# A change to a kernel

A Trainium2 kernel in raw Bass. Each change is traced through the code before it is run; then its result is given, and at the end why.

## The kernel

This version passes the check below. Parts that the changes do not touch are left out, as marked.

~~~python
from contextlib import ExitStack
import concourse.bass as bass
from concourse import mybir
ALU = mybir.AluOpType
ACT = mybir.ActivationFunctionType
F32 = mybir.dt.float32
I32 = mybir.dt.int32
U32 = mybir.dt.uint32
X = mybir.AxisListType.X
P = 128
EPS = 1e-5
NEG = -1e30
PAD = -3e38
STAGES = 9
RING = 3
GROUP = 6
PER_STEP = 3
EXPERTS_PER_STEP = 2
def decoder_layer_program(nc, x, ctx, q_mask, Wq, Wk, Wv, Wo, bo, gamma, beta, Ws, W, w, xb, Wcw, bcw,
                          Wcb, bcb, gate_w, gate_b, w1, b1, w2, b2, wg, bg, w3, b3, out):
    B, L, D = x.shape
    T = ctx.shape[1]
    E, _, FF = w1.shape
    C = L // P
    FC = FF // P
    STEPS = E // EXPERTS_PER_STEP
    FIRST = T - STEPS * PER_STEP * GROUP
    Q4 = 4
    QT = -(-T // Q4)
    QW = P // Q4
    TP = Q4 * QT
    GROUPS = 1 + STEPS * PER_STEP
    assert D == P and L == C * P and 0 < FIRST <= GROUP and T % Q4 == 1 and QT <= QW
    LN = {}
    for kind in [(k, b) for b in range(B) for k in ("in", "attn", "x")] + [("ffn", b) for b in range(B)]:
        LN[kind] = len(LN)
    XB, WX, WCW, WCB = 3 * E * FC, 3 * E * FC + 1, 3 * E * FC + 2, 3 * E * FC + 3
    NROWS = 3 * E * FC + 4
    with ExitStack() as stack:
        def sb(name, shape, dt=F32):
            return stack.enter_context(nc.sbuf_tensor(name, shape, dt))
        def sem(name):
            return stack.enter_context(nc.semaphore(name))
        bank = [stack.enter_context(nc.psum_tensor(f"bank{i}", [P, 512], F32)) for i in range(8)]
        x_sb = sb("x_sb", [P, B * C, D])
        ctx_sb = sb("ctx_sb", [T, B, D])
        mask_i = sb("mask_i", [P, B, T], I32)
        wqkvo = sb("wqkvo", [P, 4, D])
# ... lines 49 to 62 left out
        cols = sb("cols", [P, NROWS])
        ctxT = sb("ctxT", [P, B * T])
        WvT = sb("WvT", [P, P])
        WvWo = sb("WvWo", [P, P])
        txtT = sb("txtT", [P, B * T])
# ... lines 68 to 88 left out
        AT = sb("AT", [P, B, P])
        Cm = sb("Cm", [P, B, P])
        res = sb("res", [P, B, C, D])
        nrm = sb("nrm", [P, B, C, D])
        x1 = sb("x1", [P, B, C, D])
        h1 = sb("h1", [P, B, C, D])
        h1T = sb("h1T", [P, B, L])
        FT = sb("FT", [P, B, L])
        pre = sb("pre", [P, RING, GROUP, L])
        tanh_out = sb("tanh_out", [P, RING, GROUP, L])
        rhoT = sb("rhoT", [P, L])
        rho = sb("rho", [P, C, Q4, QT])
        rmax = sb("rmax", [P, C])
        att = sb("att", [P, 3, C, TP])
        sums = sb("sums", [P, 3, C])
        rden = sb("rden", [P, C])
# ... lines 105 to 125 left out
        attn_w_in, ctx_in, rows_in, ln_rows_in, xw_in, small_in = (
            sem(n) for n in ("attn_w_in", "ctx_in", "rows_in", "ln_rows_in", "xw_in", "small_in"))
        expert_w_in = [sem(f"expert_w_in{h}") for h in range(EXPERTS_PER_STEP)]
        out_stored = sem("out_stored")
        zeroed, ident_ready, consts_ready, rstd_ready, pool_rows = (
# ... lines 131 to 133 left out
        v = {n: sem("v_" + n) for n in (
            "cols", "WvT", "WvWo", "txt", "h0", "neg_kmax", "neg_qmax", "kE", "AT", "C", "h1", "added",
            "exp_in", "wsbs_pre", "h2", "dtop", "we", "weT", "z", "acc", "acc_start")}
        a = {n: sem("a_" + n) for n in (
            "h0T", "kexp", "qexp", "qET", "h1T", "FT", "rhoT", "tanh", "att", "wsbs", "h2T", "etop", "x2b", "silu")}
        t = {n: sem("t_" + n) for n in (
            "cols", "WvWo", "txt", "h0T", "q", "k", "kE", "qET", "AT", "C", "out", "h1T", "FT", "rhoT",
            "rho", "h2T", "gate", "weT", "b3", "x12", "g", "y")}
        block = stack.enter_context(nc.Block())
        def text_group(b, step, j):
            if step is None:
                return b * T, FIRST, 0, GROUPS * b
            return b * T + FIRST + (step * PER_STEP + j) * GROUP, GROUP, (1 + j) % RING, \
                GROUPS * b + 1 + step * PER_STEP + j
        def positive(value):
            return not (isinstance(value, int) and value <= 0)
        attention_banks = [bank[0:4], bank[4:7] + [bank[3]]]
        end_bank = [bank[6], bank[7]]
        def expert_no(b, step, j):
            return E * b + step * EXPERTS_PER_STEP + j
        @block.sync
        def _(sp):
# ... lines 156 to 158 left out
            for i, m in enumerate((Wq, Wk, Wv, Wo)):
                sp.dma_start(wqkvo[:, i, :], m).then_inc(attn_w_in, 16)
            for i, m in enumerate((bo, gamma, beta)):
                sp.dma_start(ln_rows[:, i, :], m.rearrange("(o d) -> o d", o=1).broadcast_to([P, D]))\
# ... lines 163 to 165 left out
            def load_expert(e, h):
# ... lines 167 to 170 left out
                sp.dma_start(w3_sb[:, h, :, :], w3[e].rearrange("(k p) f -> p k f", p=P))\
                    .then_inc(expert_w_in[h], 16)
            for h in range(EXPERTS_PER_STEP):
                load_expert(h, h)
            for b in range(B):
                with sp.Fori(1 if b == 0 else 0, STEPS) as step:
                    for h in range(EXPERTS_PER_STEP):
                        sp.wait_ge(t["y"], expert_no(b, step, h) - 1)
                        load_expert(step * EXPERTS_PER_STEP + h, h)
                sp.wait_ge(v["acc"], E * (b + 1))
                sp.dma_start(out[b].rearrange("(c p) d -> p c d", p=P), acc[:, b, :, :])\
                    .then_inc(out_stored, 16)
            sp.wait_ge(out_stored, 16 * B)
        @block.gpsimd
        def _(pool):
            nc.gpsimd.memset(ident[:], 0.0).then_inc(zeroed, 1)
# ... lines 187 to 216 left out
        def _(act):
# ... lines 218 to 225 left out
            act.dma_start(rows[WCB:WCB + 1, :], Wcb).then_inc(rows_in, 16)
            act.dma_start(ctx_sb[:], ctx.rearrange("b t d -> t b d")).then_inc(ctx_in, 16)
            act.dma_start(mask_i[:], q_mask.rearrange("(o b) t -> o b t", o=1).broadcast_to([P, B, T]))\
                .then_inc(small_in, 16)
            act.dma_start(small[:, 0:E], gate_b.rearrange("(o e) -> o e", o=1).broadcast_to([P, E]))\
                .then_inc(small_in, 16)
            act.dma_start(small[:, E:E + 1], bcw.rearrange("(o e) -> o e", o=1).broadcast_to([P, 1]))\
                .then_inc(small_in, 16)
            act.dma_start(small[:, E + 1:E + 2], bcb.rearrange("(o e) -> o e", o=1).broadcast_to([P, 1]))\
                .then_inc(small_in, 16)
            act.dma_start(gate_sb[:], gate_w).then_inc(small_in, 16)
            act.dma_start(b3_sb[:], b3).then_inc(small_in, 16)
            def attention(b, stage):
                A, Q, K, M = attention_banks[b]
                if stage == 1:
                    act.wait_ge(t["h0T"], b + 1)
                    nc.scalar.copy(h0T[:, b, :], A[:, :]).then_inc(a["h0T"], 1)
                if stage == 2:
                    act.wait_ge(t["k"], b + 1)
                    act.wait_ge(v["neg_kmax"], b + 1)
                    nc.scalar.activation(kET[:, b, :], K[:, :], ACT.Exp, bias=neg_kmax[:, b:b + 1],
                                         accum_out=ksum[:, b:b + 1]).then_inc(a["kexp"], 1)
                    act.wait_ge(v["neg_qmax"], b + 1)
                    for c in range(C):
                        nc.scalar.activation(qE[:, b, c, :], Q[:, c * P:(c + 1) * P], ACT.Exp,
                                             bias=neg_qmax[:, b, c:c + 1],
                                             accum_out=qsum[:, b, c:c + 1]).then_inc(a["qexp"], 1)
                if stage == 3:
                    act.wait_ge(t["qET"], b + 1)
                    nc.scalar.copy(qET[:, b, :], Q[:, :]).then_inc(a["qET"], 1)
                if stage == 8:
                    act.wait_ge(t["h1T"], b + 1)
                    nc.scalar.copy(h1T[:, b, :], M[:, :]).then_inc(a["h1T"], 1)
                    act.wait_ge(t["FT"], b + 1)
                    nc.scalar.activation(FT[:, b, :], A[:, :], ACT.Identity, bias=cols[:, XB:XB + 1])\
                        .then_inc(a["FT"], 1)
            def tanh_group(b, step, j):
                _, n, slot, g = text_group(b, step, j)
                act.wait_ge(v["added"], g + 1)
                used = g if step is None else g - RING + 1
                if not (isinstance(used, int) and used <= 0):
                    act.wait_ge(t["rho"], used)
                nc.scalar.activation(tanh_out[:, slot, 0:n, :], pre[:, slot, 0:n, :], ACT.Tanh)\
                    .then_inc(a["tanh"], 1)
            def cross_end(b, stage):
                if stage == 0:
                    act.wait_ge(t["rho"], GROUPS * (b + 1))
                    nc.scalar.copy(rhoT[:], bank[7][:, :]).then_inc(a["rhoT"], 1)
                if stage == 1:
                    act.wait_ge(v["exp_in"], b + 1)
                    nc.scalar.activation(att[:, 0, :, :], rho[:].rearrange("p c q i -> p c (q i)"),
                                         ACT.Exp).then_inc(a["att"], 1)
                    act.wait_ge(v["wsbs_pre"], b + 1)
                    nc.scalar.activation(wsbs[:, 0, :], wsbs_pre[:, 0, :], ACT.Tanh, bias=small[:, E:E + 1])
                    nc.scalar.activation(wsbs[:, 1, :], wsbs_pre[:, 1, :], ACT.Tanh,
                                         bias=small[:, E + 1:E + 2]).then_inc(a["wsbs"], 1)
                if stage == 3:
                    act.wait_ge(t["h2T"], b + 1)
                    nc.scalar.copy(h2T[:, b, :], end_bank[b][:, :]).then_inc(a["h2T"], 1)
                if stage == 4:
                    act.wait_ge(v["dtop"], b + 1)
                    nc.scalar.activation(etop[:], dtop[:], ACT.Exp).then_inc(a["etop"], 1)
            def gate_half(b, step, h):
                n = expert_no(b, step, h)
                for c in range(FC):
                    act.wait_ge(t["x12"], FC * n + c + 1)
                    if positive(FC * (n - 1) + c + 1):
                        act.wait_ge(v["z"], FC * (n - 1) + c + 1)
                    e = step * EXPERTS_PER_STEP + h
                    nc.scalar.activation(x2b[:, c, :], bank[2 * c + 1][:, :], ACT.Identity,
                                         bias=cols[:, bass.ds(E * FC + FC * e + c, 1)]).then_inc(a["x2b"], 1)
            def silu_half(b, step, h):
                n = expert_no(b, step, h)
                e = step * EXPERTS_PER_STEP + h
                for c in range(FC):
                    act.wait_ge(t["g"], FC * n + c + 1)
                    nc.scalar.activation(s[:, c, :], bank[4 + c][:, :], ACT.Silu,
                                         bias=cols[:, bass.ds(2 * E * FC + FC * e + c, 1)])\
                        .then_inc(a["silu"], 1)
            def experts(b, step, groups=0):
                for h in range(EXPERTS_PER_STEP):
                    gate_half(b, step, h)
                    if groups:
                        tanh_group(b + 1, step + 1, h)
                    silu_half(b, step, h)
                for j in range(EXPERTS_PER_STEP, groups):
                    tanh_group(b + 1, step + 1, j)
            act.wait_ge(v["cols"], 1)
            act.wait_ge(small_in, 16 * 6)
            for stage in range(STAGES):
                attention(0, stage)
            for g in range(GROUPS):
                tanh_group(0, *((g - 1) // PER_STEP, (g - 1) % PER_STEP) if g else (None, 0))
                attention(1, g)
            tanh_group(1, None, 0)
            cross_end(0, 0)
            tanh_group(1, 0, 0)
            cross_end(0, 1)
            tanh_group(1, 0, 1)
            cross_end(0, 3)
            cross_end(0, 4)
            tanh_group(1, 0, 2)
            experts(0, 0, PER_STEP)
            with act.Fori(1, STEPS - 1) as step:
                experts(0, step, PER_STEP)
            gate_half(0, STEPS - 1, 0)
            silu_half(0, STEPS - 1, 0)
            cross_end(1, 0)
            gate_half(0, STEPS - 1, 1)
            cross_end(1, 1)
            silu_half(0, STEPS - 1, 1)
            cross_end(1, 3)
            gate_half(1, 0, 0)
            silu_half(1, 0, 0)
            cross_end(1, 4)
            gate_half(1, 0, 1)
            silu_half(1, 0, 1)
            with act.Fori(1, STEPS) as step:
                experts(1, step)
        @block.tensor
        def _(pe):
            def transposed(out_ap, in_ap, k):
                return nc.tensor.transpose(out_ap, in_ap, ident[0:k, 0:k])
            def attention(b, stage):
                A, Q, K, M = attention_banks[b]
                if stage == 1:
                    pe.wait_ge(v["h0"], b + 1)
                    for c in range(C):
                        mm = transposed(A[:, c * P:(c + 1) * P], h0[:, b, c, :], P)
                    mm.then_inc(t["h0T"], 1)
                    pe.wait_ge(a["h0T"], b + 1)
                    nc.tensor.matmul(K[:, :], wqkvo[:, 1, :], h0T[:, b, :], start=True, stop=True)\
                        .then_inc(t["k"], 1)
                    for c in range(C):
                        mm = nc.tensor.matmul(Q[:, c * P:(c + 1) * P], h0T[:, b, c * P:(c + 1) * P],
                                              wqkvo[:, 0, :], start=True, stop=True)
                    mm.then_inc(t["q"], 1)
                if stage == 3:
                    pe.wait_ge(a["kexp"], b + 1)
                    for c in range(C):
                        mm = transposed(A[:, c * P:(c + 1) * P], kET[:, b, c * P:(c + 1) * P], P)
                    mm.then_inc(t["kE"], 1)
                    pe.wait_ge(a["qexp"], C * (b + 1))
                    for c in range(C):
                        mm = transposed(Q[:, c * P:(c + 1) * P], qE[:, b, c, :], P)
                    mm.then_inc(t["qET"], 1)
                if stage == 4:
                    pe.wait_ge(v["kE"], b + 1)
                    for c in range(C):
                        mm = nc.tensor.matmul(K[:, 0:P], h0[:, b, c, :], kE[:, b, c, :],
                                              start=(c == 0), stop=(c == C - 1))
                    mm.then_inc(t["AT"], 1)
                    pe.wait_ge(v["AT"], b + 1)
                    nc.tensor.matmul(K[:, P:2 * P], AT[:, b, :], WvWo[:], start=True, stop=True)\
                        .then_inc(t["C"], 1)
                if stage == 5:
                    pe.wait_ge(a["qET"], b + 1)
                    pe.wait_ge(v["C"], b + 1)
                    for c in range(C):
                        mm = nc.tensor.matmul(A[:, c * P:(c + 1) * P], qET[:, b, c * P:(c + 1) * P],
                                              Cm[:, b, :], start=True, stop=True)
                    mm.then_inc(t["out"], 1)
                if stage == 8:
                    pe.wait_ge(v["h1"], b + 1)
                    for c in range(C):
                        mm = transposed(M[:, c * P:(c + 1) * P], h1[:, b, c, :], P)
                    mm.then_inc(t["h1T"], 1)
                    pe.wait_ge(a["h1T"], b + 1)
                    nc.tensor.matmul(A[:, :], xw[:, 1, :], h1T[:, b, :], start=True, stop=True)\
                        .then_inc(t["FT"], 1)
            def score_group(b, step, j):
                t0, n, slot, g = text_group(b, step, j)
                pe.wait_ge(a["tanh"], g + 1)
                if b and step is None:
                    pe.wait_ge(a["rhoT"], b)
                for i in range(n):
                    q, row = (t0 - b * T + i) % Q4, (t0 - b * T + i) // Q4
                    mm = nc.tensor.matmul(bank[7][q * QW:(q + 1) * QW, :],
                                          w_pad[:, QW - 1 - row:2 * QW - 1 - row],
                                          tanh_out[:, slot, i, :], start=(row == 0),
                                          stop=(t0 - b * T + i + Q4 >= T))
                mm.then_inc(t["rho"], 1)
            def cross_end(b, stage):
                R = end_bank[b]
                if stage == 0:
                    pe.wait_ge(a["rhoT"], b + 1)
                    for c in range(C):
                        mm = transposed(R[:, c * P:(c + 1) * P], rhoT[:, c * P:(c + 1) * P], P)
                    mm.then_inc(t["rhoT"], 1)
                if stage == 3:
                    pe.wait_ge(v["h2"], b + 1)
                    for c in range(C):
                        mm = transposed(R[:, c * P:(c + 1) * P], h2[:, c, :], P)
                    mm.then_inc(t["h2T"], 1)
                    pe.wait_ge(a["h2T"], b + 1)
                    for c in range(C):
                        mm = nc.tensor.matmul(R[:, c * E:(c + 1) * E], h2T[:, b, c * P:(c + 1) * P],
                                              gate_sb[:], start=True, stop=True)
                    mm.then_inc(t["gate"], 1)
                if stage == 5:
                    pe.wait_ge(v["we"], b + 1)
                    for c in range(C):
                        mm = transposed(R[0:E, c * P:(c + 1) * P], we[:, b, c, :], P)
                    mm.then_inc(t["weT"], 1)
                    pe.wait_ge(v["weT"], b + 1)
                    for c in range(C):
                        mm = nc.tensor.matmul(R[:, c * P:(c + 1) * P], weT[:, c * P:(c + 1) * P],
                                              b3_sb[:], start=True, stop=True)
                    mm.then_inc(t["b3"], 1)
            def expert_up(b, step, h):
                n = expert_no(b, step, h)
                pe.wait_ge(expert_w_in[h], (step + (STEPS * b + 1)) * 64)
                for c in range(FC):
                    if positive(FC * (n - 1) + c + 1):
                        pe.wait_ge(v["z"], FC * (n - 1) + c + 1)
                    nc.tensor.matmul(bank[2 * c][:, :], w1_sb[:, h, c * P:(c + 1) * P], h2T[:, b, :],
                                     start=True, stop=True)
                    nc.tensor.matmul(bank[2 * c + 1][:, :], w2_sb[:, h, c * P:(c + 1) * P], h2T[:, b, :],
                                     start=True, stop=True).then_inc(t["x12"], 1)
            def expert_gate(b, step, h):
                n = expert_no(b, step, h)
                for c in range(FC):
                    if positive(FC * (n - 1) + c + 1):
                        pe.wait_ge(a["silu"], FC * (n - 1) + c + 1)
                    for k in range(FC):
                        if c == 0:
                            pe.wait_ge(v["z"], FC * n + k + 1)
                        mm = nc.tensor.matmul(bank[4 + c][:, :], wg_sb[:, h, k, c * P:(c + 1) * P],
                                              z[:, k, :], start=(k == 0), stop=(k == FC - 1))
                    mm.then_inc(t["g"], 1)
            def expert_down(b, step, h):
                n = expert_no(b, step, h)
                pe.wait_ge(a["silu"], FC * n + FC)
                if positive(n):
                    pe.wait_ge(v["acc"], n)
                for c in range(C):
                    for k in range(FC):
                        mm = nc.tensor.matmul(bank[6][:, c * P:(c + 1) * P], s[:, k, c * P:(c + 1) * P],
                                              w3_sb[:, h, k, :], start=(k == 0), stop=(k == FC - 1))
                mm.then_inc(t["y"], 1)
            pe.wait_ge(ident_ready, 1)
            pe.wait_ge(rows_in, 16 * 7)
            transposed(bank[7][:, 0:NROWS], rows[:], NROWS)
            pe.wait_ge(ctx_in, 16)
            for b in range(B):
                transposed(bank[7][:, NROWS + b * T:NROWS + (b + 1) * T], ctx_sb[:, b, :], T)
            pe.wait_ge(attn_w_in, 64)
            transposed(bank[7][:, 256:384], wqkvo[:, 2, :], P).then_inc(t["cols"], 1)
            pe.wait_ge(v["cols"], 1)
            nc.tensor.matmul(bank[6][:, 0:P], WvT[:], wqkvo[:, 3, :], start=True, stop=True)\
                .then_inc(t["WvWo"], 1)
            pe.wait_ge(xw_in, 32)
            nc.tensor.matmul(bank[7][:, 0:B * T], xw[:, 0, :], ctxT[:], start=True, stop=True)
            for i, col in enumerate((WCW, WCB)):
                mm = nc.tensor.matmul(bank[7][:, (1 + i) * B * T:(2 + i) * B * T],
                                      cols[:, col:col + 1].broadcast_to([P, P]), ctxT[:],
                                      start=True, stop=True)
            mm.then_inc(t["txt"], 1)
            for stage in range(STAGES):
                attention(0, stage)
            pe.wait_ge(v["WvWo"], 1)
            pe.wait_ge(v["txt"], 1)
            for g in range(GROUPS):
                score_group(0, *((g - 1) // PER_STEP, (g - 1) % PER_STEP) if g else (None, 0))
                attention(1, g)
            cross_end(0, 0)
            score_group(1, None, 0)
            cross_end(0, 3)
            score_group(1, 0, 0)
            score_group(1, 0, 1)
            cross_end(0, 5)
            score_group(1, 0, 2)
            pe.wait_ge(v["acc_start"], 1)
            for step in range(STEPS):
                more = step + 1 < STEPS
                expert_up(0, step, 0)
                if more:
                    score_group(1, step + 1, 0)
                if step:
                    expert_down(0, step - 1, 1)
                expert_gate(0, step, 0)
                if not more:
                    cross_end(1, 0)
                expert_up(0, step, 1)
                if more:
                    score_group(1, step + 1, 1)
                expert_down(0, step, 0)
                expert_gate(0, step, 1)
                if more:
                    score_group(1, step + 1, 2)
                else:
                    expert_down(0, step, 1)
                    cross_end(1, 3)
            expert_up(1, 0, 0)
            expert_gate(1, 0, 0)
            expert_up(1, 0, 1)
            cross_end(1, 5)
            expert_down(1, 0, 0)
            expert_gate(1, 0, 1)
            with pe.Fori(1, STEPS) as step:
                expert_up(1, step, 0)
                expert_down(1, step - 1, 1)
                expert_gate(1, step, 0)
                expert_up(1, step, 1)
                expert_down(1, step, 0)
                expert_gate(1, step, 1)
            expert_down(1, STEPS - 1, 1)
        @block.vector
        def _(dve):
            links = 0
            def link(ins):
                nonlocal links
                links += 1
                ins.then_inc(chain, 1)
                dve.wait_ge(chain, links)
            def norm_stats(src):
                for c in range(C):
                    last = nc.vector.bn_stats(stats[:, c, :], src[:, c, :])
                link(last)
                for c in range(C):
                    last = nc.vector.bn_aggr(moments[:, c, :], stats[:, c, :])
                link(last)
                nc.vector.tensor_scalar(var_eps[:], moments[:, :, 1], EPS, None, ALU.add)\
                    .then_inc(var_ready, 1)
            def norm_apply(which, src, dst):
                dve.wait_ge(rstd_ready, LN[which] + 1)
                for c in range(C):
                    last = nc.vector.tensor_scalar(dst[:, c, :], src[:, c, :], moments[:, c, 0:1],
                                                   rstd[:, c:c + 1], ALU.subtract, ALU.mult)
                return last
            def attention(b, stage):
                A, Q, K, M = attention_banks[b]
                xs = x_sb[:, b * C:(b + 1) * C]
                if stage == 0:
                    dve.wait_ge(x_in[b], 16)
                    norm_stats(xs)
                    norm_apply(("in", b), xs, h0[:, b]).then_inc(v["h0"], 1)
                if stage == 2:
                    dve.wait_ge(t["k"], b + 1)
                    nc.vector.tensor_reduce(neg_kmax[:, b:b + 1], K[:, :], X, ALU.max, negate=True)\
                        .then_inc(v["neg_kmax"], 1)
                    dve.wait_ge(t["q"], b + 1)
                    nc.vector.tensor_reduce(neg_qmax[:, b, :], Q[:, :].rearrange("p (c d) -> p c d", c=C),
                                            X, ALU.max, negate=True).then_inc(v["neg_qmax"], 1)
                if stage == 3:
                    dve.wait_ge(t["kE"], b + 1)
                    nc.vector.tensor_copy(kE[:, b].rearrange("p c d -> p (c d)"), A[:, :])\
                        .then_inc(v["kE"], 1)
                if stage == 4:
                    dve.wait_ge(a["kexp"], b + 1)
                    nc.vector.reciprocal(rk[:, b:b + 1], ksum[:, b:b + 1])
                    dve.wait_ge(a["qexp"], C * (b + 1))
                    link(nc.vector.reciprocal(rq[:, b, :], qsum[:, b, :]))
                    dve.wait_ge(t["AT"], b + 1)
                    nc.vector.tensor_copy(AT[:, b, :], K[:, 0:P]).then_inc(v["AT"], 1)
                    dve.wait_ge(t["C"], b + 1)
                    nc.vector.tensor_scalar(Cm[:, b, :], K[:, P:2 * P], rk[:, b:b + 1], float(D) ** -0.5,
                                            ALU.mult, ALU.mult).then_inc(v["C"], 1)
                if stage == 5:
                    dve.wait_ge(t["out"], b + 1)
                    dve.wait_ge(pool_rows, 2 * (b + 1))
                    for c in range(C):
                        last = nc.vector.scalar_tensor_tensor(
                            out=res[:, b, c, :], in0=A[:, c * P:(c + 1) * P], scalar=rq[:, b, c:c + 1],
                            in1=h0bo[:, b, c, :], op0=ALU.mult, op1=ALU.add)
                    link(last)
                    norm_stats(res[:, b])
                if stage == 6:
                    link(norm_apply(("attn", b), res[:, b], nrm[:, b]))
                    link(nc.vector.tensor_tensor(nrm[:, b], nrm[:, b],
                                                 ln_rows[:, 1:2, :].broadcast_to([P, C, D]), ALU.mult))
                    link(nc.vector.tensor_tensor(x1[:, b], nrm[:, b], xbeta[:, b], ALU.add))
                if stage == 7:
                    norm_stats(x1[:, b])
                if stage == 8:
                    norm_apply(("x", b), x1[:, b], h1[:, b]).then_inc(v["h1"], 1)
            def add_group(b, step, j):
                t0, n, slot, g = text_group(b, step, j)
                used = g if step is None else g - RING + 1
                if not (isinstance(used, int) and used <= 0):
                    dve.wait_ge(a["tanh"], used)
                for i in range(n):
                    last = nc.vector.tensor_scalar(pre[:, slot, i, :], FT[:, b, :],
                                                   txtT[:, bass.ds(t0 + i, 1)], None, ALU.add)
                last.then_inc(v["added"], 1)
            def cross_end(b, stage):
                R = end_bank[b]
                if stage == 0:
                    dve.wait_ge(t["rhoT"], b + 1)
                    if b > 0:
                        dve.wait_ge(a["att"], b)
                    link(nc.vector.tensor_tensor(
                        rho[:], R[:, :].rearrange("p (c q i) -> p c q i", c=C, q=Q4)[:, :, :, 0:QT],
                        mask_f[:, b].unsqueeze(1).broadcast_to([P, C, Q4, QT]), ALU.add))
                    r = rho[:].rearrange("p c q i -> p c (q i)")
                    link(nc.vector.tensor_reduce(rmax[:], r, X, ALU.max))
                    nc.vector.tensor_tensor(r, r, rmax[:].unsqueeze(2).broadcast_to([P, C, TP]),
# ... lines 623 to 648 left out
                if stage == 4:
# ... lines 650 to 671 left out
                    link(last)
                    nc.vector.tensor_tensor(we[:, b], we[:, b], we1[:], ALU.add).then_inc(v["we"], 1)
                if stage == 5:
                    dve.wait_ge(t["weT"], b + 1)
                    nc.vector.tensor_copy(weT[:], R[0:E, :]).then_inc(v["weT"], 1)
                    dve.wait_ge(t["b3"], b + 1)
                    nc.vector.tensor_tensor(acc[:, b], R[:, :].rearrange("p (c d) -> p c d", c=C), x2[:],
                                            ALU.add).then_inc(v["acc_start"], 1)
                    dve.wait_ge(v["acc_start"], b + 1)
            def glu(b, step, h):
                n = expert_no(b, step, h)
                e = step * EXPERTS_PER_STEP + h
                for c in range(FC):
                    dve.wait_ge(a["x2b"], FC * n + c + 1)
                    nc.vector.scalar_tensor_tensor(out=z[:, c, :], in0=bank[2 * c][:, :],
                                                   scalar=cols[:, bass.ds(FC * e + c, 1)],
                                                   in1=x2b[:, c, :], op0=ALU.add, op1=ALU.mult)\
                        .then_inc(v["z"], 1)
            def accumulate(b, step, h):
                n = expert_no(b, step, h)
                e = step * EXPERTS_PER_STEP + h
                dve.wait_ge(t["y"], n + 1)
                if positive(n):
                    dve.wait_ge(v["acc"], n)
                for c in range(C):
                    last = nc.vector.scalar_tensor_tensor(out=acc[:, b, c, :],
                                                          in0=bank[6][:, c * P:(c + 1) * P],
                                                          scalar=we[:, b, c, bass.ds(e, 1)],
                                                          in1=acc[:, b, c, :], op0=ALU.mult, op1=ALU.add)
                last.then_inc(v["acc"], 1)
            attention(0, 0)
            dve.wait_ge(t["cols"], 1)
            nc.vector.tensor_copy(cols[:], bank[7][:, 0:NROWS])
            nc.vector.tensor_copy(ctxT[:], bank[7][:, NROWS:NROWS + B * T])
            nc.vector.tensor_copy(WvT[:], bank[7][:, 256:384]).then_inc(v["cols"], 1)
            nc.vector.memset(w_pad[:], 0.0)
            nc.vector.memset(cwcb[:], 0.0)
            link(nc.vector.memset(mask_f[:], PAD))
            dve.wait_ge(t["WvWo"], 1)
            nc.vector.tensor_copy(WvWo[:], bank[6][:, 0:P]).then_inc(v["WvWo"], 1)
            for stage in range(1, STAGES):
                attention(0, stage)
                if stage == 2:
                    dve.wait_ge(v["cols"], 1)
                    nc.vector.tensor_copy(w_pad[:, QW - 1:QW], cols[:, WX:WX + 1])
                    dve.wait_ge(small_in, 16 * 6)
                    dve.wait_ge(t["txt"], 1)
                    nc.vector.tensor_copy(txtT[:], bank[7][:, 0:B * T])
                    full = (QT - 1) * Q4
                    for b in range(B):
                        for i in range(2):
                            at = (1 + i) * B * T + b * T
                            nc.vector.tensor_copy(
                                cwcb[:, i, b, :, 0:QT - 1],
                                bank[7][:, at:at + full].rearrange("p (i q) -> p q i", q=Q4))
                            nc.vector.tensor_copy(cwcb[:, i, b, 0, QT - 1:QT],
                                                  bank[7][:, at + full:at + T])
                        nc.vector.tensor_scalar(
                            mask_f[:, b, :, 0:QT - 1],
                            mask_i[:, b, 0:full].rearrange("p (i q) -> p q i", q=Q4),
                            -1.0, 1.0, ALU.mult, ALU.add)
                        last = nc.vector.tensor_scalar(mask_f[:, b, 0, QT - 1:QT], mask_i[:, b, full:T],
                                                       -1.0, 1.0, ALU.mult, ALU.add)
                    link(last)
                    for b in range(B):
                        nc.vector.tensor_scalar(mask_f[:, b, :, 0:QT - 1], mask_f[:, b, :, 0:QT - 1],
                                                NEG, None, ALU.mult)
                        nc.vector.tensor_scalar(mask_f[:, b, 0, QT - 1:QT], mask_f[:, b, 0, QT - 1:QT],
                                                NEG, None, ALU.mult)
                    dve.wait_ge(consts_ready, 2)
                    nc.vector.tensor_copy(expert_id[:], expert_i[:]).then_inc(v["txt"], 1)
                    dve.wait_ge(v["txt"], 1)
            dve.wait_ge(a["FT"], 1)
            for g in range(GROUPS):
                add_group(0, *((g - 1) // PER_STEP, (g - 1) % PER_STEP) if g else (None, 0))
                attention(1, g)
            dve.wait_ge(a["FT"], 2)
            add_group(1, None, 0)
            add_group(1, 0, 0)
            cross_end(0, 0)
            cross_end(0, 1)
            add_group(1, 0, 1)
            cross_end(0, 2)
            cross_end(0, 3)
            cross_end(0, 4)
            cross_end(0, 5)
            add_group(1, 0, 2)
            def experts(step):
                glu(0, step, 0)
                add_group(1, step + 1, 0)
                if positive(step):
                    accumulate(0, step - 1, 1)
                glu(0, step, 1)
                add_group(1, step + 1, 1)
                accumulate(0, step, 0)
                add_group(1, step + 1, 2)
            experts(0)
            with dve.Fori(1, STEPS - 1) as step:
                experts(step)
            glu(0, STEPS - 1, 0)
            accumulate(0, STEPS - 2, 1)
            cross_end(1, 0)
            glu(0, STEPS - 1, 1)
            cross_end(1, 1)
            cross_end(1, 2)
            accumulate(0, STEPS - 1, 0)
            cross_end(1, 3)
            accumulate(0, STEPS - 1, 1)
            glu(1, 0, 0)
            cross_end(1, 4)
            glu(1, 0, 1)
            cross_end(1, 5)
            accumulate(1, 0, 0)
            with dve.Fori(1, STEPS) as step:
                glu(1, step, 0)
                accumulate(1, step - 1, 1)
                glu(1, step, 1)
                accumulate(1, step, 0)
            accumulate(1, STEPS - 1, 1)
_INS = ["x", "ctx_1024", "mask_BxS2_ik0", "L0_attn_Wq", "L0_attn_Wk", "L0_attn_Wv", "L0_attn_Wo",
        "L0_attn_bo", "L0_attn_gamma", "L0_attn_beta", "L0_xattn_Ws", "L0_xattn_W", "L0_xattn_w",
# ... lines 793 to 795 left out
def kernel(**inputs):
    import numpy as _np
    import concourse.bacc as _bacc
    from concourse import mybir as _mybir
# ... lines 800 to 802 left out
    for name in _INS:
        a = _np.ascontiguousarray(inputs[name])
        arrays[f"in_{name}_dram"] = a
        args.append(nc.dram_tensor(f"in_{name}_dram", a.shape, _mybir.dt.from_np(a.dtype),
                                   kind="ExternalInput").ap())
    out = nc.dram_tensor("out_dram", inputs["x"].shape, _mybir.dt.float32, kind="ExternalOutput").ap()
# ... lines 809 to 812 left out
~~~

## The check

Each version is built for the chip and then run in the instruction-level simulator with its race detector on. The run must end, and the outputs must be finite and agree with the reference within bounds. A version can fail by a data race, a semaphore race, a deadlock, NaN or inf, wrong values, a read of memory that it has not written, or a refusal by the build. The simulator fills memory that was never written with NaN and refuses most reads of bytes that still belong to an earlier tile.

## Change 1, to the kernel above

~~~diff
--- before.py
+++ after.py
@@ -13,8 +13,7 @@
 PAD = -3e38
 STAGES = 9
 RING = 3
-GROUP = 6
-PER_STEP = 3
+GROUP = 8
 EXPERTS_PER_STEP = 2
 def decoder_layer_program(nc, x, ctx, q_mask, Wq, Wk, Wv, Wo, bo, gamma, beta, Ws, W, w, xb, Wcw, bcw,
                           Wcb, bcb, gate_w, gate_b, w1, b1, w2, b2, wg, bg, w3, b3, out):
@@ -24,12 +23,12 @@
     C = L // P
     FC = FF // P
     STEPS = E // EXPERTS_PER_STEP
-    FIRST = T - STEPS * PER_STEP * GROUP
+    GROUPS = -(-T // GROUP)
+    FIRST = T - (GROUPS - 1) * GROUP
     Q4 = 4
     QT = -(-T // Q4)
     QW = P // Q4
     TP = Q4 * QT
-    GROUPS = 1 + STEPS * PER_STEP
     assert D == P and L == C * P and 0 < FIRST <= GROUP and T % Q4 == 1 and QT <= QW
     LN = {}
     for kind in [(k, b) for b in range(B) for k in ("in", "attn", "x")] + [("ffn", b) for b in range(B)]:
@@ -94,8 +93,7 @@
         h1 = sb("h1", [P, B, C, D])
         h1T = sb("h1T", [P, B, L])
         FT = sb("FT", [P, B, L])
-        pre = sb("pre", [P, RING, GROUP, L])
-        tanh_out = sb("tanh_out", [P, RING, GROUP, L])
+        ring = sb("ring", [P, RING, GROUP, L])
         rhoT = sb("rhoT", [P, L])
         rho = sb("rho", [P, C, Q4, QT])
         rmax = sb("rmax", [P, C])
@@ -140,11 +138,16 @@
             "cols", "WvWo", "txt", "h0T", "q", "k", "kE", "qET", "AT", "C", "out", "h1T", "FT", "rhoT",
             "rho", "h2T", "gate", "weT", "b3", "x12", "g", "y")}
         block = stack.enter_context(nc.Block())
-        def text_group(b, step, j):
-            if step is None:
-                return b * T, FIRST, 0, GROUPS * b
-            return b * T + FIRST + (step * PER_STEP + j) * GROUP, GROUP, (1 + j) % RING, \
-                GROUPS * b + 1 + step * PER_STEP + j
+        def text_group(g):
+            b, k = divmod(g, GROUPS)
+            return b, FIRST + (k - 1) * GROUP if k else 0, GROUP if k else FIRST, g % RING
+        def spread(first):
+            groups = list(range(first, B * GROUPS))
+            return [groups[2 * e:2 * e + 1] for e in range(E)], [groups[2 * e + 1:2 * e + 2] for e in range(E)]
+        add_after_glu, add_after_acc = spread(GROUPS + 3)
+        tanh_before_silu, tanh_after_silu = spread(GROUPS + 2)
+        score_after_up, score_after_gate = spread(GROUPS + 1)
+        end_stages = [([], [])] * (E - 3) + [([0], [1]), ([2], [3]), ([4], [5])]
         def positive(value):
             return not (isinstance(value, int) and value <= 0)
         attention_banks = [bank[0:4], bank[4:7] + [bank[3]]]
@@ -257,15 +260,15 @@
                     act.wait_ge(t["h1T"], b + 1)
                     nc.scalar.copy(h1T[:, b, :], M[:, :]).then_inc(a["h1T"], 1)
                     act.wait_ge(t["FT"], b + 1)
+                    if b == 0:
+                        act.wait_ge(v["cols"], 1)
+                        act.wait_ge(small_in, 16 * 6)
                     nc.scalar.activation(FT[:, b, :], A[:, :], ACT.Identity, bias=cols[:, XB:XB + 1])\
                         .then_inc(a["FT"], 1)
-            def tanh_group(b, step, j):
-                _, n, slot, g = text_group(b, step, j)
+            def tanh_group(g):
+                _, _, n, slot = text_group(g)
                 act.wait_ge(v["added"], g + 1)
-                used = g if step is None else g - RING + 1
-                if not (isinstance(used, int) and used <= 0):
-                    act.wait_ge(t["rho"], used)
-                nc.scalar.activation(tanh_out[:, slot, 0:n, :], pre[:, slot, 0:n, :], ACT.Tanh)\
+                nc.scalar.activation(ring[:, slot, 0:n, :], ring[:, slot, 0:n, :], ACT.Tanh)\
                     .then_inc(a["tanh"], 1)
             def cross_end(b, stage):
                 if stage == 0:
@@ -302,46 +305,33 @@
                     nc.scalar.activation(s[:, c, :], bank[4 + c][:, :], ACT.Silu,
                                          bias=cols[:, bass.ds(2 * E * FC + FC * e + c, 1)])\
                         .then_inc(a["silu"], 1)
-            def experts(b, step, groups=0):
-                for h in range(EXPERTS_PER_STEP):
-                    gate_half(b, step, h)
-                    if groups:
-                        tanh_group(b + 1, step + 1, h)
-                    silu_half(b, step, h)
-                for j in range(EXPERTS_PER_STEP, groups):
-                    tanh_group(b + 1, step + 1, j)
-            act.wait_ge(v["cols"], 1)
-            act.wait_ge(small_in, 16 * 6)
             for stage in range(STAGES):
                 attention(0, stage)
             for g in range(GROUPS):
-                tanh_group(0, *((g - 1) // PER_STEP, (g - 1) % PER_STEP) if g else (None, 0))
+                tanh_group(g)
                 attention(1, g)
-            tanh_group(1, None, 0)
             cross_end(0, 0)
-            tanh_group(1, 0, 0)
+            tanh_group(GROUPS)
             cross_end(0, 1)
-            tanh_group(1, 0, 1)
+            tanh_group(GROUPS + 1)
             cross_end(0, 3)
             cross_end(0, 4)
-            tanh_group(1, 0, 2)
-            experts(0, 0, PER_STEP)
-            with act.Fori(1, STEPS - 1) as step:
-                experts(0, step, PER_STEP)
-            gate_half(0, STEPS - 1, 0)
-            silu_half(0, STEPS - 1, 0)
-            cross_end(1, 0)
-            gate_half(0, STEPS - 1, 1)
-            cross_end(1, 1)
-            silu_half(0, STEPS - 1, 1)
-            cross_end(1, 3)
-            gate_half(1, 0, 0)
-            silu_half(1, 0, 0)
-            cross_end(1, 4)
-            gate_half(1, 0, 1)
-            silu_half(1, 0, 1)
-            with act.Fori(1, STEPS) as step:
-                experts(1, step)
+            for e in range(E):
+                step, h = divmod(e, EXPERTS_PER_STEP)
+                gate_half(0, step, h)
+                for g in tanh_before_silu[e]:
+                    tanh_group(g)
+                for stage in end_stages[e][0]:
+                    cross_end(1, stage)
+                silu_half(0, step, h)
+                for g in tanh_after_silu[e]:
+                    tanh_group(g)
+                for stage in end_stages[e][1]:
+                    cross_end(1, stage)
+            with act.Fori(0, STEPS) as step:
+                for h in range(EXPERTS_PER_STEP):
+                    gate_half(1, step, h)
+                    silu_half(1, step, h)
         @block.tensor
         def _(pe):
             def transposed(out_ap, in_ap, k):
@@ -393,17 +383,17 @@
                     pe.wait_ge(a["h1T"], b + 1)
                     nc.tensor.matmul(A[:, :], xw[:, 1, :], h1T[:, b, :], start=True, stop=True)\
                         .then_inc(t["FT"], 1)
-            def score_group(b, step, j):
-                t0, n, slot, g = text_group(b, step, j)
+            def score_group(g):
+                b, t0, n, slot = text_group(g)
                 pe.wait_ge(a["tanh"], g + 1)
-                if b and step is None:
+                if b and t0 == 0:
                     pe.wait_ge(a["rhoT"], b)
                 for i in range(n):
-                    q, row = (t0 - b * T + i) % Q4, (t0 - b * T + i) // Q4
+                    q, row = (t0 + i) % Q4, (t0 + i) // Q4
                     mm = nc.tensor.matmul(bank[7][q * QW:(q + 1) * QW, :],
                                           w_pad[:, QW - 1 - row:2 * QW - 1 - row],
-                                          tanh_out[:, slot, i, :], start=(row == 0),
-                                          stop=(t0 - b * T + i + Q4 >= T))
+                                          ring[:, slot, i, :], start=(row == 0),
+                                          stop=(t0 + i + Q4 >= T))
                 mm.then_inc(t["rho"], 1)
             def cross_end(b, stage):
                 R = end_bank[b]
@@ -464,16 +454,22 @@
                                               w3_sb[:, h, k, :], start=(k == 0), stop=(k == FC - 1))
                 mm.then_inc(t["y"], 1)
             pe.wait_ge(ident_ready, 1)
+            pe.wait_ge(attn_w_in, 64)
+            attention(0, 1)
+            transposed(bank[7][:, 256:384], wqkvo[:, 2, :], P)
             pe.wait_ge(rows_in, 16 * 7)
             transposed(bank[7][:, 0:NROWS], rows[:], NROWS)
             pe.wait_ge(ctx_in, 16)
             for b in range(B):
-                transposed(bank[7][:, NROWS + b * T:NROWS + (b + 1) * T], ctx_sb[:, b, :], T)
-            pe.wait_ge(attn_w_in, 64)
-            transposed(bank[7][:, 256:384], wqkvo[:, 2, :], P).then_inc(t["cols"], 1)
+                mm = transposed(bank[7][:, NROWS + b * T:NROWS + (b + 1) * T], ctx_sb[:, b, :], T)
+            mm.then_inc(t["cols"], 1)
+            attention(0, 3)
             pe.wait_ge(v["cols"], 1)
             nc.tensor.matmul(bank[6][:, 0:P], WvT[:], wqkvo[:, 3, :], start=True, stop=True)\
                 .then_inc(t["WvWo"], 1)
+            pe.wait_ge(v["WvWo"], 1)
+            attention(0, 4)
+            attention(0, 5)
             pe.wait_ge(xw_in, 32)
             nc.tensor.matmul(bank[7][:, 0:B * T], xw[:, 0, :], ctxT[:], start=True, stop=True)
             for i, col in enumerate((WCW, WCB)):
@@ -481,45 +477,35 @@
                                       cols[:, col:col + 1].broadcast_to([P, P]), ctxT[:],
                                       start=True, stop=True)
             mm.then_inc(t["txt"], 1)
-            for stage in range(STAGES):
-                attention(0, stage)
-            pe.wait_ge(v["WvWo"], 1)
+            attention(0, 8)
             pe.wait_ge(v["txt"], 1)
             for g in range(GROUPS):
-                score_group(0, *((g - 1) // PER_STEP, (g - 1) % PER_STEP) if g else (None, 0))
-                attention(1, g)
+                score_group(g)
+                if g > 0:
+                    attention(1, g)
             cross_end(0, 0)
-            score_group(1, None, 0)
             cross_end(0, 3)
-            score_group(1, 0, 0)
-            score_group(1, 0, 1)
+            score_group(GROUPS)
             cross_end(0, 5)
-            score_group(1, 0, 2)
             pe.wait_ge(v["acc_start"], 1)
-            for step in range(STEPS):
-                more = step + 1 < STEPS
-                expert_up(0, step, 0)
-                if more:
-                    score_group(1, step + 1, 0)
-                if step:
-                    expert_down(0, step - 1, 1)
-                expert_gate(0, step, 0)
-                if not more:
-                    cross_end(1, 0)
-                expert_up(0, step, 1)
-                if more:
-                    score_group(1, step + 1, 1)
-                expert_down(0, step, 0)
-                expert_gate(0, step, 1)
-                if more:
-                    score_group(1, step + 1, 2)
-                else:
-                    expert_down(0, step, 1)
-                    cross_end(1, 3)
+            for e in range(E):
+                step, h = divmod(e, EXPERTS_PER_STEP)
+                expert_up(0, step, h)
+                for g in score_after_up[e]:
+                    score_group(g)
+                if e:
+                    expert_down(0, *divmod(e - 1, EXPERTS_PER_STEP))
+                for stage in end_stages[e][0]:
+                    cross_end(1, stage)
+                expert_gate(0, step, h)
+                for g in score_after_gate[e]:
+                    score_group(g)
+                for stage in end_stages[e][1]:
+                    cross_end(1, stage)
             expert_up(1, 0, 0)
+            expert_down(0, STEPS - 1, 1)
             expert_gate(1, 0, 0)
             expert_up(1, 0, 1)
-            cross_end(1, 5)
             expert_down(1, 0, 0)
             expert_gate(1, 0, 1)
             with pe.Fori(1, STEPS) as step:
@@ -599,14 +585,13 @@
                     norm_stats(x1[:, b])
                 if stage == 8:
                     norm_apply(("x", b), x1[:, b], h1[:, b]).then_inc(v["h1"], 1)
-            def add_group(b, step, j):
-                t0, n, slot, g = text_group(b, step, j)
-                used = g if step is None else g - RING + 1
-                if not (isinstance(used, int) and used <= 0):
-                    dve.wait_ge(a["tanh"], used)
+            def add_group(g):
+                b, t0, n, slot = text_group(g)
+                if g >= RING:
+                    dve.wait_ge(t["rho"], g - RING + 1)
                 for i in range(n):
-                    last = nc.vector.tensor_scalar(pre[:, slot, i, :], FT[:, b, :],
-                                                   txtT[:, bass.ds(t0 + i, 1)], None, ALU.add)
+                    last = nc.vector.tensor_scalar(ring[:, slot, i, :], FT[:, b, :],
+                                                   txtT[:, b * T + t0 + i:b * T + t0 + i + 1], None, ALU.add)
                 last.then_inc(v["added"], 1)
             def cross_end(b, stage):
                 R = end_bank[b]
@@ -700,18 +685,20 @@
                                                           in1=acc[:, b, c, :], op0=ALU.mult, op1=ALU.add)
                 last.then_inc(v["acc"], 1)
             attention(0, 0)
-            dve.wait_ge(t["cols"], 1)
-            nc.vector.tensor_copy(cols[:], bank[7][:, 0:NROWS])
-            nc.vector.tensor_copy(ctxT[:], bank[7][:, NROWS:NROWS + B * T])
-            nc.vector.tensor_copy(WvT[:], bank[7][:, 256:384]).then_inc(v["cols"], 1)
             nc.vector.memset(w_pad[:], 0.0)
             nc.vector.memset(cwcb[:], 0.0)
             link(nc.vector.memset(mask_f[:], PAD))
-            dve.wait_ge(t["WvWo"], 1)
-            nc.vector.tensor_copy(WvWo[:], bank[6][:, 0:P]).then_inc(v["WvWo"], 1)
             for stage in range(1, STAGES):
                 attention(0, stage)
                 if stage == 2:
+                    dve.wait_ge(t["cols"], 1)
+                    nc.vector.tensor_copy(cols[:], bank[7][:, 0:NROWS])
+                    nc.vector.tensor_copy(ctxT[:], bank[7][:, NROWS:NROWS + B * T])
+                    nc.vector.tensor_copy(WvT[:], bank[7][:, 256:384]).then_inc(v["cols"], 1)
+                if stage == 3:
+                    dve.wait_ge(t["WvWo"], 1)
+                    nc.vector.tensor_copy(WvWo[:], bank[6][:, 0:P]).then_inc(v["WvWo"], 1)
+                if stage == 5:
                     dve.wait_ge(v["cols"], 1)
                     nc.vector.tensor_copy(w_pad[:, QW - 1:QW], cols[:, WX:WX + 1])
                     dve.wait_ge(small_in, 16 * 6)
@@ -741,46 +728,36 @@
                     dve.wait_ge(consts_ready, 2)
                     nc.vector.tensor_copy(expert_id[:], expert_i[:]).then_inc(v["txt"], 1)
                     dve.wait_ge(v["txt"], 1)
+            attention(1, 0)
             dve.wait_ge(a["FT"], 1)
             for g in range(GROUPS):
-                add_group(0, *((g - 1) // PER_STEP, (g - 1) % PER_STEP) if g else (None, 0))
-                attention(1, g)
+                add_group(g)
+                if g > 0:
+                    attention(1, g)
             dve.wait_ge(a["FT"], 2)
-            add_group(1, None, 0)
-            add_group(1, 0, 0)
-            cross_end(0, 0)
-            cross_end(0, 1)
-            add_group(1, 0, 1)
-            cross_end(0, 2)
-            cross_end(0, 3)
+            add_group(GROUPS)
+            add_group(GROUPS + 1)
+            for stage in range(4):
+                cross_end(0, stage)
+            add_group(GROUPS + 2)
             cross_end(0, 4)
             cross_end(0, 5)
-            add_group(1, 0, 2)
-            def experts(step):
-                glu(0, step, 0)
-                add_group(1, step + 1, 0)
-                if positive(step):
-                    accumulate(0, step - 1, 1)
-                glu(0, step, 1)
-                add_group(1, step + 1, 1)
-                accumulate(0, step, 0)
-                add_group(1, step + 1, 2)
-            experts(0)
-            with dve.Fori(1, STEPS - 1) as step:
-                experts(step)
-            glu(0, STEPS - 1, 0)
-            accumulate(0, STEPS - 2, 1)
-            cross_end(1, 0)
-            glu(0, STEPS - 1, 1)
-            cross_end(1, 1)
-            cross_end(1, 2)
-            accumulate(0, STEPS - 1, 0)
-            cross_end(1, 3)
+            for e in range(E):
+                step, h = divmod(e, EXPERTS_PER_STEP)
+                glu(0, step, h)
+                for g in add_after_glu[e]:
+                    add_group(g)
+                for stage in end_stages[e][0]:
+                    cross_end(1, stage)
+                if e:
+                    accumulate(0, *divmod(e - 1, EXPERTS_PER_STEP))
+                for g in add_after_acc[e]:
+                    add_group(g)
+                for stage in end_stages[e][1]:
+                    cross_end(1, stage)
+            glu(1, 0, 0)
             accumulate(0, STEPS - 1, 1)
-            glu(1, 0, 0)
-            cross_end(1, 4)
             glu(1, 0, 1)
-            cross_end(1, 5)
             accumulate(1, 0, 0)
             with dve.Fori(1, STEPS) as step:
                 glu(1, step, 0)
~~~

### Trace

1. The diff, in order.
 - Constants: GROUP 6 becomes 8, PER_STEP goes, GROUPS and FIRST are derived from T.
 - Buffers: `pre` and `tanh_out` become one `ring` [P, RING, GROUP, L].
 - `text_group(g)` uses slot g % RING; `spread` and `end_stages` lay groups and cross_end(1, ·) over E experts.
 - ACT: the `cols` and `small_in` waits move to attention stage 8; tanh works in place in `ring`; static expert loop for b=0, `Fori(0, STEPS)` for b=1.
 - PE: attention(0, ·) is interleaved with the cols, WvWo and txt set-up (banks 7 and 6); the expert loop is rewritten; at its end `expert_up(1, 0, 0)` stands before `expert_down(0, STEPS - 1, 1)`.
 - DVE: add_group waits on t["rho"]; the cols, WvWo and text copies move to stages 2, 3 and 5; attention(1, 0) moves ahead; at the end `glu(1, 0, 0)` stands before `accumulate(0, STEPS - 1, 1)`.
 - The sync block has no hunk.

2. Sizes. B is 2 from the bank tables, FC is 2 from banks 2c, 2c+1 and 4+c. T and E are not printed; E=8, STEPS=4, T=77 satisfies the old assert (77-72=5) and gives GROUPS=10, FIRST=77-72=5, 20 groups in all. The ring costs 3*8*512*4 = 49,152 bytes with L=512, against 73,728 for the pair it replaces. Space closes.

3. Does in-place tanh overwrite a slot still in use? Group g waits `t["rho"]` >= g-2, so scores 0..g-3 are complete, and g-3 is the slot's last user. Group 3 waits 1 and reuses slot 0; group 10 waits 8 and reuses slot 1 after group 7; group 19 waits 17 and reuses slot 1 after 16. ACT waits `v["added"]` >= g+1 and PE waits `a["tanh"]` >= g+1. Slot reuse is ordered.

4. Start-up on PE. attention(0, 1) uses banks 0, 1, 2; the transposes go to bank 7 and raise t["cols"] on the last. DVE copies at the end of stage 2 and raises v["cols"]; PE waits that before the WvWo matmul in bank 6 and, in queue order, before the txt matmuls overwrite bank 7. attention(0, 4) reads WvWo after `pe.wait_ge(v["WvWo"], 1)`. DVE at stage 5 needs t["txt"], which PE issues after attention(0, 5) and before attention(0, 8). No cycle: h1 comes later on DVE, and PE asks for it only after raising txt. Score groups touch bank 7 only after `pe.wait_ge(v["txt"], 1)`.

5. Are `cols` and `small` read on ACT before being written? Their first ACT use is the FT bias for `cols`; both waits now stand directly before it for b=0, and every later use follows on the same queue. That closes.

6. Interleaving with attention(1, ·): DVE runs add(0), add(1), attention(1, 1), add(2), attention(1, 2). attention(1, 2) needs t["k"] = 2, which PE raises in attention(1, 1) after score(1); score(1) needs added 2, already there. At g=8, DVE add(8) waits rho 6, then h1; PE does score(8), then stage 8. All nine stages fit since GROUPS=10.

7. Middle of the expert loop, E=8. add lists start at 13, tanh at 12, score at 11. For e=0: PE up(0), score(11), gate(0), score(12); DVE glu(0), add(13) waiting rho 11, add(14) waiting rho 12; ACT tanh(12), silu, tanh(13). For e=1: score(13) needs tanh(13), issued after silu(0), which needs gate(0), already issued on PE. `s` is protected because down(e-1) precedes gate(e), whose t["g"] releases silu(e). At e=4 score(19) is the last group.

8. The cross_end(1, ·) stages at e=5, 6, 7. ACT stage 0 needs rho 20, reached at e=4. PE's transposes to bank 7 follow a["rhoT"] = 2. At e=6 PE stage 3 waits v["h2"], produced by DVE after acc(5), which needs down(5), already issued on PE before gate(6). At e=7 dtop and etop run before silu(7). cross_end's body is partly left out; the printed waits show no cycle here.

9. Weights within b=0. SP waits `t["y"]` >= `expert_no(b, step, h) - 1` before loading expert n, so n=2 needs y>=1, meaning down(0). PE issues down(0) inside trip e=1, before up(2). For n=7, y>=6 means down(5), in trip e=6. This holds.

10. The boundary between batches. After trip e=7 PE has issued down(6), so t["y"] reaches 7. Next is `expert_up(1, 0, 0)`, beginning with `pe.wait_ge(expert_w_in[h], (step + (STEPS * b + 1)) * 64)`: h=0, step=0, b=1, hence (0+5)*64 = 320. Who supplies the fifth 64 on expert_w_in[0]? The initial load gives 64, and the b=0 Fori(1, 4) gives three more, 256 in total. The fifth comes from SP's b=1 Fori at step 0.

11. Can SP reach that Fori? Between the two loops of `for b in range(B)` stands `sp.wait_ge(v["acc"], E * (b + 1))`, for b=0 the value 8. v["acc"] gets its eighth increment from accumulate(0, 3, 1), n=7, which waits `t["y"]` >= 8. The eighth t["y"] is raised by `expert_down(0, STEPS - 1, 1)`, which now follows `expert_up(1, 0, 0)` on the PE queue. PE waits for SP, SP for DVE, DVE for PE.

12. Does anything break that loop? Parts of load_expert are left out, but the printed definition sits in the sync function, and its calls are only the initial ones and those in SP's Fori; the 64 per expert is its four DMAs of 16. Any DMA issued by that call still lies behind SP's wait. DVE closes a second cycle too: `glu(1, 0, 0)` now precedes `accumulate(0, STEPS - 1, 1)` and waits a["x2b"] = 17, which needs t["x12"] = 17 from the blocked expert_up. In the old order `expert_down(0, step, 1)` came before expert_up(1, 0, 0), and accumulate(0, STEPS - 1, 1) before glu(1, 0, 0), so acc reached 8 first.

13. The finding does not depend on E=8: for any STEPS the fifth-type load (STEPS+1 times 64) lies behind acc = E, and expert_down of the last expert lies behind that load. The b=1 loops after it on SP, PE and DVE are never reached.

14. Weighing. Ring reuse, the start-up order and the group lists close on printed waits. The batch boundary holds a cycle among PE, SP and DVE met on every schedule, at expert_w_in[0] >= 320. The forecast is a hang after batch 0's next-to-last down projection, with nothing earlier seen to fail.

Verdict before the run: it deadlocks (chance of passing: 3 in 100).

### Result

The version deadlocked.

~~~text
DeadlockException: Deadlock detected!
simulate(): machine quiescent with 7 timeline(s) still parked — deadlock:
  Core 0: DVE waits for ACT, ACT waits for PE, PE waits for SP, SP waits for DVE.
  The program has branches, so an instruction said to be still to come may never run.
  Core 0: DVE is stuck at I-1745 (TensorScalarPtr, kernel.py:671): a_x2b (Sem151) is 16 and must be >= 17. ACT I-408 (Activation, kernel.py:298) would add 1, but comes 2 instructions after I-1924, where ACT is stuck; 3 more instructions would add to it.
  Core 0: ACT is stuck at I-1924 (FusedRegOps, just before kernel.py:298): t_x12 (Sem172) is 16 and must be >= 17. PE I-1000 (Matmult, kernel.py:433) would add 1, but comes 2 instructions after I-998, where PE is stuck; 7 more instructions would add to it.
  Core 0: PE is stuck at I-998 (EventSemaphore, just before kernel.py:431): expert_w_in0 (Sem108) is 256 and must be >= 320. SP I-126 (DMACopy, kernel.py:170) would add 16, but comes 5 instructions after I-111, where SP is stuck; 3 more instructions would add to it.
  Core 0: SP is stuck at I-111 (DMACopy, kernel.py:184): v_acc (Sem137) is 7 and must be >= 8. DVE I-1753 (TensorScalarPtr, kernel.py:682) would add 1, but comes 6 instructions after I-1745, where DVE is stuck; 4 more instructions would add to it.
  Core 0: PL is stuck at I-1911 (EventSemaphore, just after kernel.py:200): barrier_Pool_Activation_PE_DVE_SP_gather (Sem96) is 0 and must be >= 4. SP I-1908 (Drain, just after kernel.py:184) would add 1, but comes 21 instructions after I-111, where SP is stuck; 3 more instructions would add to it.
~~~

## Trying a fix

Steps 10 to 12 found this. The message matches them: PE has expert_w_in0 at 256 of 320, SP v_acc at 7 of 8, and DVE and ACT a_x2b and t_x12 at 16 of 17. A repair must issue expert 8's load before SP's v_acc wait, keeping the new overlap.

~~~diff
--- before.py
+++ after.py
@@ -177,8 +177,12 @@
                 load_expert(h, h)
             for b in range(B):
-                with sp.Fori(1 if b == 0 else 0, STEPS) as step:
+                with sp.Fori(1, STEPS) as step:
                     for h in range(EXPERTS_PER_STEP):
                         sp.wait_ge(t["y"], expert_no(b, step, h) - 1)
                         load_expert(step * EXPERTS_PER_STEP + h, h)
+                if b + 1 < B:
+                    for h in range(EXPERTS_PER_STEP):
+                        sp.wait_ge(t["y"], expert_no(b + 1, 0, h) - 1)
+                        load_expert(h, h)
                 sp.wait_ge(v["acc"], E * (b + 1))
                 sp.dma_start(out[b].rearrange("(c p) d -> p c d", p=P), acc[:, b, :, :])\
~~~

With E = 8, the hoisted loads need t_y at 7 and 8. The seventh precedes the blocked expert_up; the eighth needs only that expert_up and silu 16. PE, ACT and DVE can then reach v_acc 8. Each slot's last reader still precedes its load, and the counts stay 64 per expert. The batch-0 store reads acc[:, 0], which batch 1 leaves alone. A race or wrong value hidden by the hang, perhaps around left-out lines, is the remaining risk. Chance of passing: 86 in 100.

The patched version passed the check.

The pass confirms that loading experts 8 and 9 before the `v["acc"]` wait cures the hang; the two edits to the sync block ran only together, and the patched version was not run on a chip. It keeps the change's order on PE and DVE, and puts two loads ahead of the batch 0 store. The forecast's "the eighth needs only that expert_up and silu 16" is false: `expert_down` also has `pe.wait_ge(v["acc"], n)`, here 7.

## Why change 1 failed

The rule comes from the code: a wait must not precede, on its queue, work that it depends on, directly or through other queues. In the passing kernel SP's wait was harmless, since the last down projection and accumulate of batch 0 came before batch 1's first expert. A chip would hang too (not run); the Trainium skill, "Debugging Trainium Hangs", lists an unsatisfiable set of semaphore waits as a cause of hangs.

The trace in hindsight. Steps 10 to 12 decided it, and they hold; step 12 also names the link by which DVE is actually held, in `glu(1, 0, 0)`.

Step 2's T=77 and E=8 were a guess; the message confirms E=8 and four steps through the wait values of SP and PE, but not T. Step 12 took four DMAs of 16 per expert partly from left-out lines of `load_expert`; the message bears this out with "would add 16" and "3 more instructions". Step 8 rested on left-out lines of `cross_end`, but the failing run got past those stages as far as batch 1's first expert, and the patched version ran to the end.

To carry over. When work of the next batch is moved ahead of the last work of this one, follow each wait it brings to the queue that raises the semaphore, and check that no wait standing before that raise needs, directly or through other queues, the work just moved back.
